# A change to a kernel

A Trainium2 kernel in raw Bass. Each change is traced through the code before it is run; then its result is given, and at the end why.

## The inputs

From the reference program:

~~~python
kernel_name = 'mk_prb_d2_jaxref_r8_62faa0'
~~~

The reference program's inputs, by name, type and shape:

~~~text
L0_attn_encoding: float32 [4, 1024, 128]
L0_attn_R: float32 [128, 128]
L0_ffn_gate_w: float32 [16, 128]
L0_ffn_w_gate: float32 [16, 128, 64]
L0_ffn_w_up: float32 [16, 128, 64]
L0_ffn_w_down: float32 [16, 64, 128]
L0_ffn_ws_gate: float32 [128, 64]
L0_ffn_ws_up: float32 [128, 64]
L0_ffn_ws_down: float32 [64, 128]
L1_attn_w_q: float32 [128, 128]
L1_attn_s_q: float32 []
L1_attn_b_q: float32 [128]
L1_attn_w_k: float32 [128, 128]
L1_attn_s_k: float32 []
L1_attn_b_k: float32 [128]
L1_attn_w_v: float32 [128, 128]
L1_attn_s_v: float32 []
L1_attn_b_v: float32 [128]
L1_attn_w_o: float32 [128, 128]
L1_attn_s_o: float32 []
L1_attn_b_o: float32 [128]
L1_ffn_g1: float32 [128]
L1_ffn_g2: float32 [128]
L1_ffn_w_down: float32 [128, 64]
L1_ffn_wq: float32 [64, 64]
L1_ffn_wk: float32 [64, 64]
L1_ffn_wv: float32 [64, 64]
L1_ffn_w_up: float32 [64, 128]
L1_ffn_router_w: float32 [128, 8]
L1_ffn_w1: float32 [8, 128, 256]
L1_ffn_w2: float32 [8, 256, 128]
L1_ffn_w3: float32 [8, 128, 256]
~~~

## The kernel

This version passes the check below. Parts that the changes do not touch are left out, as marked.

~~~python
from contextlib import ExitStack
import numpy as np
import concourse.bass as bass
from concourse import mybir
F32 = mybir.dt.float32
BF16 = mybir.dt.bfloat16
ALU = mybir.AluOpType
ACT = mybir.ActivationFunctionType
AX_X = mybir.AxisListType.X
P = 128
B, S, D = 4, 1024, 128
T = S // P
HALF = 512
HEADS = 16
PARTS = 3
HD = 8
HF = HD + 1
HDC = 4
HFC = HDC + 1
ROWS = PARTS * PARTS * HF
ROWSC = PARTS * PARTS * HFC
GH = 4
GROUPS = HEADS // GH
GR = GH * PARTS * HF
GRC = GH * PARTS * HFC
CW = P // GH
OC = GH * HF
MR = GH * PARTS
E0, M0 = 16, 64
E1, M1 = 8, 256
L = 64
C0 = (E0 + 1) * M0 // P + 1
C1 = E1 * M1 // P
CHUNKS = C0 + C1
STEPS = 2 * CHUNKS
EPS = 1e-5
ROUTE_SCALE = 2.5
ROUTE_EPS = 1e-20
NEG = -1e30
THETA = 10000.0
def constants():
# ... lines 42 to 68 left out
    rev0 = np.tile(E0 - np.arange(E0), (P, 1))
    rev1 = np.tile(E1 - np.arange(E1), (P, 1))
# ... lines 71 to 73 left out
    def __init__(self, eng, sem, base):
        self.eng, self.sem, self.base, self.n = eng, sem, base, 0
    def done(self, ins):
        ins.then_inc(self.sem, 1)
        self.n += 1
    def wait(self):
        self.eng.wait_ge(self.sem, self.base + self.n)
def build(nc, h):
    with ExitStack() as ctx:
        def sb(name, cols, dt=F32):
            return ctx.enter_context(nc.sbuf_tensor(name, [P, cols], dt))
        def sem(name):
            return ctx.enter_context(nc.semaphore(name))
# ... lines 87 to 91 left out
        for _ in range(4):
            picks.append(const_b[:, at:at + GH * P])
            at += GH * P
        pick_q, pick_k, pick_qc, pick_kc = picks
# ... lines 96 to 143 left out
        nmax0 = sb("nmax0", T)
        sum0 = sb("sum0", T)
        rsum = sb("rsum", T)
        routes = sb("routes", T * PARTS * CW, BF16)
        slot = lambda n: buf[:, n * S:(n + 1) * S]
        p0 = [slot(0), slot(1)]
        pT0 = slot(2)
        encR = slot(3)
        sg = [slot(4)[:, 0:HALF], slot(4)[:, HALF:]]
        gu = [slot(5)[:, 0:HALF], slot(5)[:, HALF:]]
        hid = [slot(6)[:, 0:HALF], slot(6)[:, HALF:]]
        yT = slot(7)
        routeT = slot(3)[:, 0:HALF].bitcast(BF16)
        rest = slot(0)
        small = slot(1)[:, 0:6 * T * E0]
        spin_a, spin_b = slot(1), slot(2)
        cT, qk_c, turned = slot(3), slot(4), slot(5)
        q_turn = slot(6)[0:GR, 0:HALF].bitcast(BF16)
        k_turn = slot(6)[0:GR, HALF:].bitcast(BF16)
        q_tok, k_tok, v_tok = (qkv[:, n * S:(n + 1) * S] for n in range(3))
        heads_out, heads_outT = q_tok, k_tok
        heads_c = v_tok[:, 0:T * L]
        heads_cT = v_tok[0:L, :]
        mT = k_tok[:, 0:HALF].bitcast(BF16)
        v_c = k_tok[:, HALF:]
        q_parts_c, k_parts_c = x_b[:].bitcast(BF16), xnT[:].bitcast(BF16)
        PC = T * GROUPS * GRC
        qpc = q_parts_c[:, 0:PC].rearrange("p (n a d) -> p n a d", a=PARTS, d=HFC)
        kpc = k_parts_c[:, 0:PC].rearrange("p (n a d) -> p n a d", a=PARTS, d=HFC)
        q_turn_c, k_turn_c = q_parts[0:GR, 0:S], q_parts[0:GR, S:2 * S]
        qp = q_parts[:].rearrange("p (n a d) -> p n a d", a=PARTS, d=HF)
        kp = k_parts[:].rearrange("p (n a d) -> p n a d", a=PARTS, d=HF)
        v_st = v_ones[:].rearrange("p (k j c) -> p k j c", j=GH, c=CW)
        mp = m_parts[:].rearrange("p (t j a) -> p t j a", a=PARTS, j=GH)
        rt = routes[:].rearrange("p (t a e) -> p t a e", a=PARTS, e=CW)
        ps = [ctx.enter_context(nc.psum_tensor(f"ps{n}", [P, S], F32)) for n in range(4)]
        names = """weights_in x_in out_stored setup_done var_ready std_ready tok_ready tokT_psum tokT_ready
        encr_psum encr_ready s0_psum max0_ready p0_ready pt_psum pt_ready o0_psum o0_used
        logit_psum shift1_ready e_ready route_ready rt_psum rt_ready gu_psum sg_ready gu_ready hid_ready down_done
        y_ready ytok_psum x1_ready qkv_psum qkv_used ct_psum ct_ready qkv_c_psum parts_ready parts_c_ready
        stack_psum stack_ready qc_psum qc_ready kc_psum kc_ready
        s_psum max_done m_steps m_split mt_psum mt_ready m_rows st_psum st_psum_causal p_ready p_ready_causal pv_done o_evac ot_psum
        norm_done v_staged proj_psum dve_steps rsum_done""".split()
        s = {n: sem(n) for n in names}
        block = ctx.enter_context(nc.Block())
        N_WEIGHTS = 21
        LOADED = 16 * N_WEIGHTS
        CREDIT = 2
        DVE_STEPS = 166
        M_STEPS = 5
        QKV_C_BANKS = (2, 3, 6, 7)
        PIECES = [[(j, t, half, lo, min(lo + HALF, (t + 1) * P if causal else S))
                   for j in range(GH) for t in range(T) for half, lo in enumerate(range(0, (t + 1) * P if causal else S, HALF))]
                  for causal in (False, True)]
        UNITS = [[(kc, j, max(kc * P, half * HALF) if causal else half * HALF, (half + 1) * HALF)
                  for kc in range(T) for j in range(GH) for half in range(2) if not (causal and kc * P >= (half + 1) * HALF)]
                 for causal in (False, True)]
        NP, NU = [len(p) for p in PIECES], [len(u) for u in UNITS]
        UNIT_BANKS, PIECE_BANKS = (0, 1, 2), (6, 7)
        LAST_BANKS = UNIT_BANKS + PIECE_BANKS
        SIDE_BANK = 3
        EARLY = 6
        def bank(n):
            return ps[n // 2][:, n % 2 * HALF:(n % 2 + 1) * HALF]
        def banks_of_units(kind, last):
            return LAST_BANKS if kind == 1 and last else UNIT_BANKS
        def piece_bank(kind, i):
            if kind == 1 or i < EARLY:
                return bank(PIECE_BANKS[i % 2]), 2
            return bank(((SIDE_BANK,) + PIECE_BANKS)[i % 3]), 3
        def side_bank(g, side):
            return bank(PIECE_BANKS[0] if (g, side) == (0, "k") else SIDE_BANK)
        TURNS = 2 * GH + 1
        def plan(kind, g):
            todo = [[] for _ in range(NU[kind])]
            def spread(items, lo, hi):
                for k, item in enumerate(items):
                    todo[lo + k * (hi - lo) // len(items)].append(item)
            if (kind, g) != (0, 0):
                spread([("values", 0), ("values", 1)], 1, 3)
                spread([("outputs", 0), ("outputs", 1)], 6, 8)
            stacks = {(0, 3): ((0, 8, 22), (1, 22, 61)), (1, 0): ((2, 8, 44),), (1, 1): ((3, 8, 44),)}
            for group, lo, hi in stacks.get((kind, g), ()):
                spread([("stack", group, m, side) for m in range(TURNS) for side in "qk"], lo, hi)
            if kind == 0:
                lo, hi, after = (2, 58, 0) if g < GROUPS - 1 else (23, 57, 1)
            else:
                lo, hi, after = 2, 41, 1
            if (kind, g) != (1, GROUPS - 1):
                spread([("piece", i) for i in range(NP[after])], lo, hi)
                todo[hi + 1].append(("maxima", 0))
            return todo
        ST_PSUM, P_READY = ("st_psum", "st_psum_causal"), ("p_ready", "p_ready_causal")
        def pieces_before(b, kind, g):
            return b * GROUPS * sum(NP) + kind * GROUPS * NP[0] + g * NP[kind]
        @block.sync
        def _(sp):
            loads = [(const_b[:], h["const_b"]), (const_f[:], h["const_f"]), (R_w[:], h["R"]), (gate0[:], h["gate0"]),
                     (wg0[:], h["wg0"]), (wu0[:], h["wu0"]), (wd0[:, 0:(C0 - 1) * D], h["wd0a"]), (wd0[0:M0, (C0 - 1) * D:], h["wd0b"]),
                     (wqkv[:], h["wqkv"]), (wo[:], h["wo"]), (scale4[:], h["scale4"].partition_broadcast(P)),
                     (bias4[:], h["bias4"].partition_broadcast(P)), (g1[:], h["g1"]), (g2[:], h["g2"].partition_broadcast(P)),
                     (w_down[:], h["w_down"]), (wqkv1[0:L, :], h["wqkv1"]), (w_up[0:L, :], h["w_up"]), (router[:], h["router"]),
                     (wg1[:], h["wg1"]), (wu1[:], h["wu1"]), (wd1[:], h["wd1"])]
            x_view = h["x"].rearrange("b (t p) d -> b p t d", p=P)
            out_view = h["out"].rearrange("b (t p) d -> b p t d", p=P)
            sp.dma_start(x_b[:].rearrange("p (t d) -> p t d", d=D), x_view[0]).then_inc(s["x_in"], 16)
            assert len(loads) == N_WEIGHTS
            for dst, src in loads:
                sp.dma_start(dst, src).then_inc(s["weights_in"], 16)
            def store(b):
                sp.wait_ge(s["x1_ready"], 2 * b + 2)
                sp.dma_start(out_view[bass.ds(b, 1)].rearrange("b p t d -> (b p) t d"),
                             res[:].rearrange("p (t d) -> p t d", d=D)).then_inc(s["out_stored"], 16)
            def max_rows(b):
                for kind, features in enumerate((HF, HFC)):
                    a = 2 * b + kind
                    with sp.Fori(0, GROUPS) as g:
                        sp.wait_ge(s["mt_ready"], a * GROUPS + g + 1)
                        for j in range(GH):
                            rows = slice(features - 1, features + 2 * PARTS * features, PARTS * features)
                            sp.dma_start(qT[rows, bass.ds((g * GH + j) * S, S)], mT[j * PARTS:(j + 1) * PARTS, :]).then_inc(s["m_rows"], 16)
            with sp.Fori(0, B - 1) as b:
                max_rows(b)
                sp.wait_ge(s["qc_psum"], (b + 1) * GROUPS * TURNS)
                sp.dma_start(x_b[:].rearrange("p (t d) -> p t d", d=D),
                             x_view[bass.ds(b + 1, 1)].rearrange("b p t d -> (b p) t d")).then_inc(s["x_in"], 16)
                store(b)
            max_rows(B - 1)
            store(B - 1)
            sp.wait_ge(s["out_stored"], 16 * B + 16)
        @block.gpsimd
        def _(pool):
            with pool.Fori(0, B) as b:
                for kind, (ready, values, hd) in enumerate((("parts_ready", v_tok, HD), ("parts_c_ready", v_c, HDC))):
                    a = 2 * b + kind
                    with pool.Fori(0, GROUPS) as g:
                        pool.wait_ge(s[ready], b + 1)
                        pool.wait_ge(s["pv_done"], CREDIT + (a * GROUPS + g) * T)
                        pool.tensor_copy(v_st[:, :, :, 0:hd], values.rearrange("p (t n) -> p t n", t=T)
                                         [:, :, bass.ds(g * GH * hd, GH * hd)].rearrange("p t (j c) -> p t j c", c=hd)).then_inc(s["v_staged"], 1)
        @block.vector
        def _(dve):
            dve.memset(v_ones[:], 0.0).then_inc(s["max_done"], CREDIT)
            dve.memset(routes[:], 0.0).then_inc(s["pv_done"], CREDIT)
            dve.memset(kp[:, :, 1:, HD:HF], 0.0).then_inc(s["norm_done"], CREDIT)
            dve.memset(kp[:, :, 0, HD:HF], 1.0).then_inc(s["kc_ready"], CREDIT)
            dve.memset(tops[:, 0:T], 0.0).then_inc(s["out_stored"], 16)
            dve.memset(tops[:, T:], 0.0).then_inc(s["stack_ready"], CREDIT)
            dve.wait_ge(s["max_done"], CREDIT)
            dve.wait_ge(s["pv_done"], CREDIT)
            dve.memset(rt[:, :, 0, E0:E0 + 1], 1.0).then_inc(s["setup_done"], 1)
            dve.memset(v_st[:, :, :, HD:HF], 1.0).then_inc(s["setup_done"], 1)
            dve.wait_ge(s["weights_in"], LOADED)
            dve.tensor_scalar(w_down[:], w_down[:], g1[:, 0:1], None, ALU.mult).then_inc(s["setup_done"], 1)
            def tiles(ap):
                return ap.rearrange("p (t c) -> p t c", t=T)
            with dve.Fori(0, B) as b:
# ... lines 301 to 317 left out
                def inverse_deviation(n):
                    dve.wait_ge(s["std_ready"], 4 * b + n + 1)
                    st.done(dve.reciprocal(rstd[:], var[:]))
                    st.wait()
                def layernorm(src, n):
                    statistics(src)
                    dve.tensor_scalar(var[:], variances, EPS, None, ALU.add).then_inc(s["var_ready"], 1)
                    inverse_deviation(n)
                    for t in range(T):
                        ins = dve.tensor_scalar(xn[:, t * D:(t + 1) * D], src[:, t * D:(t + 1) * D], means[:, t:t + 1],
                                                rstd[:, t:t + 1], ALU.subtract, ALU.mult)
                    ins.then_inc(s["tok_ready"], 1)
# ... lines 330 to 336 left out
                    def best(src, value, hot):
                        st.done(dve.tensor_reduce(value, src, AX_X, ALU.max))
                        st.wait()
                        st.done(dve.tensor_tensor(eq, src, wide(value), ALU.is_equal))
                        st.wait()
                        st.done(dve.tensor_tensor(key, eq, order, ALU.mult))
                        st.wait()
                        st.done(dve.tensor_reduce(col(4), key, AX_X, ALU.max))
                        st.wait()
                        st.done(dve.tensor_tensor(hot, key, wide(col(4)), ALU.is_equal))
                        st.wait()
# ... lines 348 to 369 left out
                def mixture(base, chunks, hid_rows):
                    for n in range(2 * chunks):
                        k = STEPS * b + base + n
                        m = hid_rows(n % chunks)
                        dve.wait_ge(s["sg_ready"], k + 1)
                        dve.tensor_tensor(gu[n % 2][0:m, :], sg[n % 2][0:m, :], ps[n % 2][0:m, HALF:], ALU.mult).then_inc(s["gu_ready"], 1)
                        if base + n >= 2:
                            dve.wait_ge(s["down_done"], k - 1)
                        dve.wait_ge(s["gu_ready"], k + 1)
                        dve.tensor_tensor(hid[n % 2][0:m, :], gu[n % 2][0:m, :], ps[3][0:m, (n % 2) * HALF:(n % 2 + 1) * HALF],
                                          ALU.mult).then_inc(s["hid_ready"], 1)
                def split(src_of, parts):
# ... lines 382 to 393 left out
                    return ins
                def piece(kind, g, i):
                    j, t, half, lo, hi = PIECES[kind][i]
                    dve.wait_ge(s["s_psum"], pieces_before(b, kind, g) + i + 1)
                    dve.tensor_reduce(nm[:, half, t, j:j + 1], piece_bank(kind, i)[0][:, 0:hi - lo],
                                      AX_X, ALU.max, negate=True).then_inc(s["max_done"], 1)
                nm = nmax[:].rearrange("p (h t j) -> p h t j", h=2, j=GH)
                def maxima(kind, g):
                    G = (2 * b + kind) * GROUPS + g
                    ms = Steps(dve, s["m_steps"], G * M_STEPS)
                    dve.wait_ge(s["max_done"], CREDIT + pieces_before(b, kind, g) + NP[kind])
                    m, r = nm[:, 0], m_rest[:].rearrange("p (t j) -> p t j", j=GH)
                    two = T // 2 if kind == 1 else 0
                    ms.done(dve.tensor_tensor(m[:, two:], m[:, two:], nm[:, 1, two:], ALU.min))
                    ms.wait()
# ... lines 409 to 418 left out
                    dve.wait_ge(s["mt_psum"], G + 1)
                    dve.tensor_copy(mT[0:MR, :], piece_bank(kind, NP[kind])[0][0:MR, :].bitcast(BF16)).then_inc(s["mt_ready"], 1)
                def stack_keys(g, m):
                    dve.wait_ge(s["kc_psum"], (b * GROUPS + g) * TURNS + m + 1)
                    if m == 0:
                        dst, src = k_turn_c, side_bank(g, "k")[0:GR, :].bitcast(BF16)
                    else:
                        at = g * GH * S + (m - 1) * HALF
                        dst, src = kT[:, at:at + HALF], side_bank(g, "k")
                    dve.tensor_scalar(dst, src, 1.0, None, ALU.mult).then_inc(s["kc_ready"], 1)
                def beside(kind, g, step):
                    G = (2 * b + kind) * GROUPS + g
                    after, later = (kind, g + 1) if step < GROUPS - 1 else (1, 0)
                    for what, *how in sum(plan(kind, step), []):
                        if what == "piece":
                            piece(after, later, how[0])
                        elif what == "maxima":
                            maxima(after, later)
                        elif what == "stack" and how[2] == "k":
                            stack_keys(how[0], how[1])
                        elif what == "outputs" and how[0] == 1:
                            outputs(G - 1, *((g - 1, kind) if step > 0 else (GROUPS - 1, 0)))
                def attentions():
                    for i in range(NP[0]):
                        piece(0, 0, i)
                    maxima(0, 0)
                    beside(0, 0, 0)
                    with dve.Fori(1, GROUPS - 1) as g:
                        beside(0, g, 1)
                    beside(0, GROUPS - 1, GROUPS - 1)
                    for g in range(GROUPS):
                        beside(1, g, g)
                    outputs((2 * b + 2) * GROUPS - 1, GROUPS - 1, 1)
                def outputs(G, g, kind):
                    hd, dst = ((HD, heads_out), (HDC, heads_c))[kind]
                    dve.wait_ge(s["ot_psum"], G + 1)
                    o = bank(SIDE_BANK)[:, 0:T * OC].rearrange("p (t j c) -> p t j c", j=GH, c=HF)
                    inv = rsum_g[:].rearrange("p (t j) -> p t j", j=GH)
                    dve.reciprocal(inv, o[:, :, :, HD]).then_inc(s["rsum_done"], 1)
                    dve.wait_ge(s["rsum_done"], G + 1)
                    dst = tiles(dst)[:, :, bass.ds(g * GH * hd, GH * hd)].rearrange("p t (j d) -> p t j d", d=hd)
                    dve.tensor_tensor(dst, o[:, :, :, 0:hd], inv.unsqueeze(3).to_broadcast([P, T, GH, hd]), ALU.mult).then_inc(s["norm_done"], 1)
# ... lines 461 to 481 left out
                top2(score.rearrange("p (t e) -> p t e", e=E0), E0, rev0, ROUTE_SCALE, ROUTE_EPS)
                mixture(0, C0, lambda c: P if c < C0 - 1 else M0)
                dve.wait_ge(s["ytok_psum"], 2 * b + 1)
                dve.wait_ge(s["o0_used"], b * T + T)
# ... lines 486 to 489 left out
                for t in range(T):
                    dve.wait_ge(s["qkv_psum"], T * b + t + 1)
                    for n, dst in enumerate((q_tok, k_tok, v_tok)):
                        ins = dve.scalar_tensor_tensor(dst[:, t * D:(t + 1) * D], bank(t % 2)[:, n * D:(n + 1) * D], scale4[:, n:n + 1],
                                                       bias4[:, n * D:(n + 1) * D], ALU.mult, ALU.add)
# ... lines 495 to 500 left out
                def rms(src, n):
                    statistics(src)
                    st.done(dve.tensor_tensor(var[:], means, means, ALU.mult))
                    st.wait()
                    dve.scalar_tensor_tensor(var[:], var[:], EPS, variances, ALU.add, ALU.add).then_inc(s["var_ready"], 1)
                    inverse_deviation(n)
# ... lines 507 to 522 left out
                over = lambda c: c.unsqueeze(2).to_broadcast([P, T, 2 * HEADS, 2])
                for out_half, (first, second, op) in enumerate(((cos, sin, ALU.subtract), (sin, cos, ALU.add))):
                    st.done(dve.tensor_tensor(left4, pairs[:, :, :, :, 0], over(first), ALU.mult))
                    st.done(dve.tensor_tensor(right4, pairs[:, :, :, :, 1], over(second), ALU.mult))
                    st.wait()
# ... lines 528 to 555 left out
                st.wait()
                dve.tensor_tensor(z, logits, wide1(tops[:, 0:T]), ALU.subtract).then_inc(s["shift1_ready"], 1)
                dve.wait_ge(s["e_ready"], 2 * b + 2)
                st.done(dve.tensor_reduce(tops[:, T:2 * T], z, AX_X, ALU.add))
                st.wait()
                st.done(dve.reciprocal(tops[:, 0:T], tops[:, T:2 * T]))
                st.wait()
                st.done(dve.tensor_tensor(prob, z, wide1(tops[:, 0:T]), ALU.mult))
                st.wait()
                top2(prob, E1, rev1, 1.0, 0.0)
                mixture(2 * C0, C1, lambda c: P)
                dve.wait_ge(s["ytok_psum"], 2 * b + 2)
                dve.tensor_tensor(res[:], x1[:], ps[0][:], ALU.add).then_inc(s["x1_ready"], 1)
                assert st.n == DVE_STEPS, st.n
        @block.scalar
        def _(act):
            act.wait_ge(s["weights_in"], LOADED)
            with act.Fori(0, B) as b:
                def root(n):
                    act.wait_ge(s["var_ready"], 4 * b + n + 1)
                    act.activation(var[:], var[:], ACT.Sqrt).then_inc(s["std_ready"], 1)
                def evacuate(n, dst, rows=P):
                    act.wait_ge(s["tokT_psum"], 5 * b + n + 1)
                    act.activation(dst[0:rows, :], ps[0][0:rows, :], ACT.Copy).then_inc(s["tokT_ready"], 1)
                def mixture(base, chunks, hid_rows):
                    for n in range(2 * chunks):
                        m = hid_rows(n % chunks)
                        act.wait_ge(s["gu_psum"], STEPS * b + base + n + 1)
                        act.activation(sg[n % 2][0:m, :], ps[n % 2][0:m, 0:HALF], ACT.Silu).then_inc(s["sg_ready"], 1)
                def leave(n):
                    act.wait_ge(s["down_done"], STEPS * b + (2 * C0, STEPS)[n])
                    act.activation(yT, ps[2][:], ACT.Copy).then_inc(s["y_ready"], 1)
                def routes_out(n):
                    act.wait_ge(s["rt_psum"], 2 * b + n + 1)
                    act.activation(routeT[0:PARTS * CW, :], ps[3][0:PARTS * CW, HALF:].bitcast(BF16), ACT.Copy).then_inc(s["rt_ready"], 1)
                def stacks(g):
                    for n in range(2 + 2 * GH):
                        act.wait_ge(s["stack_psum"], (b * GROUPS + g) * (2 + 2 * GH) + n + 1)
                        src = ps[n % 2 * 2]
                        if n < 2:
                            act.activation((q_turn, k_turn)[n], src[0:GR, 0:HALF].bitcast(BF16), ACT.Copy).then_inc(s["stack_ready"], 1)
                        else:
                            act.activation((qT, kT)[n % 2][:, bass.ds((g * GH + n // 2 - 1) * S, S)], src[:],
                                           ACT.Copy).then_inc(s["stack_ready"], 1)
                def stack_queries(g, m):
                    act.wait_ge(s["qc_psum"], (b * GROUPS + g) * TURNS + m + 1)
                    if m == 0:
                        dst, src = q_turn_c, bank(SIDE_BANK)[0:GR, :].bitcast(BF16)
                    else:
                        at = g * GH * S + (m - 1) * HALF
                        dst, src = qT[:, at:at + HALF], bank(SIDE_BANK)
                    act.activation(dst, src, ACT.Copy).then_inc(s["qc_ready"], 1)
                def outputs(G):
                    act.wait_ge(s["pv_done"], CREDIT + (G + 1) * T)
                    act.activation(o_sb[:], ps[2][:], ACT.Copy).then_inc(s["o_evac"], 1)
                def group(kind, g, step):
                    G = (2 * b + kind) * GROUPS + g
                    first = (b * GROUPS + g) * NU[kind]
                    todo = plan(kind, step)
                    banks = banks_of_units(kind, step == GROUPS - 1)
                    for i, (kc, j, lo, hi) in enumerate(UNITS[kind]):
                        if i == 4 and (kind, step) != (0, 0):
                            outputs(G - 1)
                        for what, *how in todo[i]:
                            if what == "stack" and how[2] == "q":
                                stack_queries(how[0], how[1])
                        act.wait_ge(s[ST_PSUM[kind]], first + i + 1)
                        if j == 0:
                            act.wait_ge(s["pv_done"], CREDIT + G * T + kc - 1)
                        act.activation(slot(kc % 2 * GH + j)[:, lo:hi], bank(banks[i % len(banks)])[:, 0:hi - lo], ACT.Exp,
                                       scale=SCALES[kind]).then_inc(s[P_READY[kind]], 1)
                SCALES = float(1.0 / np.sqrt(np.float32(HD))), float(1.0 / np.sqrt(np.float32(HDC)))
                def attentions():
                    group(0, 0, 0)
                    with act.Fori(1, GROUPS - 1) as g:
                        group(0, g, 1)
                    group(0, GROUPS - 1, GROUPS - 1)
                    for g in range(GROUPS):
                        group(1, g, g)
                    outputs((2 * b + 2) * GROUPS - 1)
                root(0)
                evacuate(0, xnT)
                act.wait_ge(s["encr_psum"], b + 1)
                act.activation(encR, ps[1][:], ACT.Copy).then_inc(s["encr_ready"], 1)
                for t in range(T):
                    act.wait_ge(s["max0_ready"], b * T + t + 1)
                    if t >= 2:
                        act.wait_ge(s["pt_psum"], b * T + t - 1)
                    act.activation(p0[t % 2][:, 0:(t + 1) * P], ps[t % 2][:, 0:(t + 1) * P], ACT.Exp, bias=nmax0[:, t:t + 1],
                                   accum_out=sum0[:, t:t + 1]).then_inc(s["p0_ready"], 1)
                act.wait_ge(s["logit_psum"], 2 * b + 1)
                act.activation(small[:, 0:T * E0], ps[3][:, 0:T * E0], ACT.Exp, scale=-1.0).then_inc(s["e_ready"], 1)
                routes_out(0)
                mixture(0, C0, lambda c: P if c < C0 - 1 else M0)
                leave(0)
                root(1)
                evacuate(1, xnT)
                act.wait_ge(s["ct_psum"], b + 1)
                act.activation(cT[0:L, :], ps[2][0:L, :], ACT.Copy).then_inc(s["ct_ready"], 1)
                stacks(0)
                root(2)
                with act.Fori(1, GROUPS) as g:
                    stacks(g)
                attentions()
                evacuate(2, heads_outT)
                evacuate(3, heads_cT, L)
                root(3)
                evacuate(4, xnT)
                act.wait_ge(s["shift1_ready"], b + 1)
                act.activation(small[:, 0:T * E1], small[:, 0:T * E1], ACT.Exp).then_inc(s["e_ready"], 1)
                routes_out(1)
                mixture(2 * C0, C1, lambda c: P)
                leave(1)
        @block.tensor
        def _(pe):
            pe.wait_ge(s["weights_in"], LOADED)
            pe.wait_ge(s["setup_done"], 3)
            with pe.Fori(0, B) as b:
                def turn(n, src, width=D):
                    for t in range(T):
                        dst, tile = ps[0][0:width, t * P:(t + 1) * P], src[:, t * width:(t + 1) * width]
                        ins = pe.transpose(dst, tile, ident_f) if width == D else pe.matmul(dst, tile, ident_f, start=True, stop=True)
                    ins.then_inc(s["tokT_psum"], 1)
                def mixture(which, base, chunks, hid_rows, wg, wu, wd, spread, xT):
                    def down(n):
                        half, c = n // chunks, n % chunks
                        m = hid_rows(c)
                        pe.wait_ge(s["hid_ready"], STEPS * b + base + n + 1)
                        pe.matmul(ps[2][:, half * HALF:(half + 1) * HALF], wd[0:m, c * D:(c + 1) * D], hid[n % 2][0:m, :],
                                  start=c == 0, stop=c == chunks - 1).then_inc(s["down_done"], 1)
                    for n in range(2 * chunks):
# ... lines 687 to 692 left out
                        pe.matmul(ps[n % 2][0:m, HALF:], wu[:, c * P:c * P + m], xT[:, tok], start=True, stop=True)
                        pe.matmul(ps[3][0:m, (n % 2) * HALF:(n % 2 + 1) * HALF], spread(c, m), routeT[0:PARTS * CW, tok],
                                  start=True, stop=True).then_inc(s["gu_psum"], 1)
                        if n >= 1:
# ... lines 697 to 702 left out
                def routes_in(n):
                    pe.wait_ge(s["route_ready"], 2 * b + n + 1)
                    dst = ps[3][:, HALF:].bitcast(BF16)
                    for t in range(T):
                        ins = pe.transpose(dst[0:PARTS * CW, t * P:(t + 1) * P], routes[:, t * PARTS * CW:(t + 1) * PARTS * CW], ident_b)
                    ins.then_inc(s["rt_psum"], 1)
                    pe.wait_ge(s["rt_ready"], 2 * b + n + 1)
                def turn_parts(parts, g, rows, dst):
                    for t in range(T):
                        at = (t * GROUPS + g) * rows
                        ins = pe.transpose(dst[0:GR, t * P:(t + 1) * P], parts[:, at:at + GR], ident_b)
                    return ins
                def stacks(g, n):
                    pe.wait_ge(s["stack_ready"], (b * GROUPS + g) * (2 + 2 * GH) + n - 1 + CREDIT)
                    dst = ps[n % 2 * 2]
                    if n < 2:
                        ins = turn_parts((q_parts, k_parts)[n], g, GR, dst[:, 0:HALF].bitcast(BF16))
                    else:
                        j = n // 2 - 1
                        for half in range(2):
                            ins = pe.matmul(dst[:, half * HALF:(half + 1) * HALF], (pick_q, pick_k)[n % 2][0:GR, j * P:(j + 1) * P],
                                            (q_turn, k_turn)[n % 2][:, half * HALF:(half + 1) * HALF], start=True, stop=True)
                    ins.then_inc(s["stack_psum"], 1)
                def stacks_c(g, m, side):
                    count = (b * GROUPS + g) * TURNS + m
                    if side == "q":
                        if m >= 1 or g >= 1:
                            pe.wait_ge(s["qc_ready"], count)
                        if g >= 1:
                            pe.wait_ge(s["kc_ready"], count + CREDIT)
                        parts, pick, turned_parts, done = q_parts_c, pick_qc, q_turn_c, "qc_psum"
                    else:
                        if g >= 1:
                            pe.wait_ge(s["qc_ready"], count + 1)
                        else:
                            pe.wait_ge(s["kc_ready"], count + CREDIT)
                        parts, pick, turned_parts, done = k_parts_c, pick_kc, k_turn_c, "kc_psum"
                    if m == 0:
                        ins = turn_parts(parts, g, GRC, side_bank(g, side).bitcast(BF16))
                    else:
                        j, half = (m - 1) // 2, (m - 1) % 2
                        ins = pe.matmul(side_bank(g, side), pick[0:GR, j * P:(j + 1) * P],
                                        turned_parts[:, half * HALF:(half + 1) * HALF], start=True, stop=True)
                    ins.then_inc(s[done], 1)
                def head(stacked, g, j):
                    return stacked[:, bass.ds((g * GH + j) * S, S)]
                def piece(kind, g, i):
                    j, t, half, lo, hi = PIECES[kind][i]
                    n = hi - lo
                    dst, gone = piece_bank(kind, i)
                    if i >= gone and not (kind == 0 and i == EARLY):
                        pe.wait_ge(s["max_done"], CREDIT + pieces_before(b, kind, g) + i - gone + 1)
                    ins = pe.matmul(dst[:, 0:n], head(qT, g, j)[:, t * P:(t + 1) * P], head(kT, g, j)[:, lo:hi], start=True, stop=True)
                    if kind == 1 and hi == (t + 1) * P:
                        ins = pe.matmul(dst[:, n - P:n], ident_b, mask_q, start=False, stop=True, skip_group_check=True)
                    ins.then_inc(s["s_psum"], 1)
                def maxima(kind, g):
                    pe.wait_ge(s["m_split"], (2 * b + kind) * GROUPS + g + 1)
                    dst = piece_bank(kind, NP[kind])[0][0:MR, :].bitcast(BF16)
                    for t in range(T):
                        ins = pe.transpose(dst[:, t * P:(t + 1) * P], m_parts[:, t * MR:(t + 1) * MR], ident_b)
                    ins.then_inc(s["mt_psum"], 1)
                def scores(kind, g, i, banks):
                    kc, j, lo, hi = UNITS[kind][i]
                    dst = bank(banks[i % len(banks)])
                    if i >= len(banks):
                        pe.wait_ge(s[P_READY[kind]], (b * GROUPS + g) * NU[kind] + i - len(banks) + 1)
                    ins = pe.matmul(dst[:, 0:hi - lo], head(kT, g, j)[:, kc * P:(kc + 1) * P], head(qT, g, j)[:, lo:hi], start=True, stop=True)
                    if kind == 1 and lo == kc * P:
                        ins = pe.matmul(dst[:, 0:P], ident_b, mask_k, start=False, stop=True, skip_group_check=True)
                    ins.then_inc(s[ST_PSUM[kind]], 1)
                def values(kind, g, kc, half):
                    lo, hi = max(kc * P if kind == 1 else 0, half * HALF), (half + 1) * HALF
                    if lo >= hi:
                        return
                    if kc == 0 and half == 0:
                        pe.wait_ge(s["v_staged"], (2 * b + kind) * GROUPS + g + 1)
                    done = sum(unit[0] <= kc for unit in UNITS[kind])
                    pe.wait_ge(s[P_READY[kind]], (b * GROUPS + g) * NU[kind] + done)
                    for j in range(GH):
                        ins = pe.matmul(ps[2][CW * j:CW * (j + 1), lo:hi], v_st[:, kc, j, :], slot(kc % 2 * GH + j)[:, lo:hi],
                                        start=kc == 0, stop=kc == T - 1, skip_group_check=True)
                    if half == 1:
                        ins.then_inc(s["pv_done"], 1)
                def outputs(G, half):
                    if half == 0:
                        pe.wait_ge(s["norm_done"], CREDIT + G)
                        pe.wait_ge(s["o_evac"], G + 1)
                    for t in range(half * T // 2, (half + 1) * T // 2):
                        ins = pe.matmul(bank(SIDE_BANK)[:, OC * t:OC * (t + 1)], o_sb[:, t * P:(t + 1) * P], pick_o, start=True, stop=True)
                    if half == 1:
                        ins.then_inc(s["ot_psum"], 1)
                def group(kind, g, step):
                    G = (2 * b + kind) * GROUPS + g
                    after, later = (kind, g + 1) if step < GROUPS - 1 else (1, 0)
                    before = (kind, g - 1) if step > 0 else (0, GROUPS - 1)
                    todo = plan(kind, step)
                    banks = banks_of_units(kind, step == GROUPS - 1)
                    pe.wait_ge(s["m_rows"], 16 * GH * (G + 1))
                    for i, (kc, j, lo, hi) in enumerate(UNITS[kind]):
                        if i == 0 and (kind, step) != (0, 0):
                            pe.wait_ge(s[P_READY[before[0]]], (b * GROUPS + before[1] + 1) * NU[before[0]])
                        scores(kind, g, i, banks)
                        if kc >= 1 and hi == S and j % 2 == 1:
                            values(kind, g, kc - 1, j // 2)
                        for what, *how in todo[i]:
                            if what == "values":
                                values(*before, T - 1, how[0])
                            elif what == "outputs":
                                outputs(G - 1, how[0])
                            elif what == "stack":
                                if how[1:] == [0, "q"]:
                                    pe.wait_ge(s["norm_done"], CREDIT + G)
                                stacks_c(*how)
                            elif what == "piece":
                                if how[0] == 0 and after == 1:
                                    pe.wait_ge(s["qc_ready"], (b * GROUPS + later + 1) * TURNS)
                                    pe.wait_ge(s["kc_ready"], (b * GROUPS + later + 1) * TURNS + CREDIT)
                                if how[0] == EARLY and after == 0 and step > 0:
                                    pe.wait_ge(s["norm_done"], CREDIT + G)
                                piece(after, later, how[0])
                            else:
                                maxima(after, later)
                def attentions():
                    pe.wait_ge(s["parts_ready"], b + 1)
                    each = 2 + 2 * GH
                    for n in range(each):
                        stacks(0, n)
                    pe.wait_ge(s["stack_ready"], CREDIT + b * GROUPS * each + each)
                    pe.wait_ge(s["parts_c_ready"], b + 1)
                    out = each
                    for i in range(NP[0]):
                        piece(0, 0, i)
                        while out - each < (GROUPS - 1) * each * (i + 1) // NP[0]:
                            stacks(out // each, out % each)
                            out += 1
                    maxima(0, 0)
                    pe.wait_ge(s["stack_ready"], CREDIT + (b + 1) * GROUPS * each)
                    group(0, 0, 0)
                    with pe.Fori(1, GROUPS - 1) as g:
                        group(0, g, 1)
                    group(0, GROUPS - 1, GROUPS - 1)
                    for g in range(GROUPS):
                        group(1, g, g)
                    values(1, GROUPS - 1, T - 1, 0)
                    values(1, GROUPS - 1, T - 1, 1)
                pe.wait_ge(s["tok_ready"], 3 * b + 1)
                turn(0, xn)
                pe.wait_ge(s["tokT_ready"], 5 * b + 1)
                for half in range(2):
                    ins = pe.matmul(ps[1][:, half * HALF:(half + 1) * HALF], R_w[:], xnT[:, half * HALF:(half + 1) * HALF], start=True, stop=True)
                ins.then_inc(s["encr_psum"], 1)
                pe.wait_ge(s["encr_ready"], b + 1)
                def scores0(t):
                    if t >= 2:
                        pe.wait_ge(s["p0_ready"], b * T + t - 1)
                    keys = (t + 1) * P
                    for lo in range(0, keys, HALF):
                        hi = min(keys, lo + HALF)
                        pe.matmul(ps[t % 2][:, lo:hi], encR[:, t * P:(t + 1) * P], xnT[:, lo:hi], start=True, stop=True)
                    pe.matmul(ps[t % 2][:, t * P:keys], ident_b, mask_q, start=False, stop=True, skip_group_check=True).then_inc(s["s0_psum"], 1)
                scores0(0)
                for t in range(T):
                    if t + 1 < T:
                        scores0(t + 1)
                    pe.wait_ge(s["p0_ready"], b * T + t + 1)
                    if t >= 1:
                        pe.wait_ge(s["pt_ready"], b * T + t)
                    for j in range(t + 1):
                        ins = pe.transpose(ps[2][:, j * P:(j + 1) * P], p0[t % 2][:, j * P:(j + 1) * P], ident_f)
                    ins.then_inc(s["pt_psum"], 1)
                    pe.wait_ge(s["pt_ready"], b * T + t + 1)
                    if t >= 2:
                        pe.wait_ge(s["o0_used"], b * T + t - 1)
                    for j in range(t + 1):
                        ins = pe.matmul(ps[3][:, (t % 2) * HALF:(t % 2) * HALF + D], pT0[:, j * P:(j + 1) * P], xn[:, j * D:(j + 1) * D],
                                        start=j == 0, stop=j == t)
# ... lines 880 to 884 left out
                routes_in(0)
                mixture(0, 0, C0, lambda c: P if c < C0 - 1 else M0, wg0, wu0, wd0,
                        lambda c, m: sel0[0:PARTS * CW, c * P:c * P + m], xnT)
                pe.wait_ge(s["tok_ready"], 3 * b + 2)
# ... lines 889 to 903 left out
                turn(2, heads_out)
                outputs((2 * b + 2) * GROUPS - 1, 0)
                outputs((2 * b + 2) * GROUPS - 1, 1)
                pe.wait_ge(s["tokT_ready"], 5 * b + 3)
                for t in range(T):
# ... lines 909 to 924 left out
def kernel(**inputs):
# ... lines 926 to 929 left out
    cb, cf = constants()
    side = lambda w: w.transpose(1, 0, 2).reshape(w.shape[1], -1)
    rows = lambda w: w.reshape(-1, P, D).transpose(1, 0, 2).reshape(P, -1)
    a = {
        "const_b": cb.astype(ml_dtypes.bfloat16), "const_f": cf,
        "x": i["L0_attn_encoding"], "R": i["L0_attn_R"], "gate0": i["L0_ffn_gate_w"].T,
        "wg0": np.concatenate([side(i["L0_ffn_w_gate"]), i["L0_ffn_ws_gate"]], axis=1),
        "wu0": np.concatenate([side(i["L0_ffn_w_up"]), i["L0_ffn_ws_up"]], axis=1),
        "wd0a": rows(i["L0_ffn_w_down"].reshape(-1, D)), "wd0b": i["L0_ffn_ws_down"],
        "wqkv": np.concatenate([i[f"L1_attn_w_{n}"].T for n in "qkv"], axis=1), "wo": i["L1_attn_w_o"].T,
        "scale4": np.stack([i[f"L1_attn_s_{n}"].reshape(()) for n in "qkvo"]),
        "bias4": np.concatenate([i[f"L1_attn_b_{n}"] for n in "qkvo"]),
        "g1": i["L1_ffn_g1"].reshape(D, 1), "g2": i["L1_ffn_g2"],
        "w_down": i["L1_ffn_w_down"], "wqkv1": np.concatenate([i[f"L1_ffn_w{n}"] for n in "qkv"], axis=1),
        "w_up": i["L1_ffn_w_up"], "router": i["L1_ffn_router_w"],
        "wg1": side(i["L1_ffn_w1"]), "wu1": side(i["L1_ffn_w3"]), "wd1": rows(i["L1_ffn_w2"].reshape(-1, D)),
    }
    nc = bacc.Bacc("TRN2", target_bir_lowering=False, num_devices=1)
    arrays, h = {}, {}
    for name, v in a.items():
        v = np.ascontiguousarray(v)
        arrays[f"in_{name}"] = v
        h[name] = nc.dram_tensor(f"in_{name}", v.shape, mybir.dt.from_np(v.dtype), kind="ExternalInput").ap()
    h["out"] = nc.dram_tensor("out_0", (B, S, D), F32, kind="ExternalOutput").ap()
# ... lines 954 to 957 left out
~~~

## The check

Each version is built for the chip and then run in the instruction-level simulator with its race detector on. The run must end, and the outputs must be finite and agree with the reference within bounds. A version can fail by a data race, a semaphore race, a deadlock, NaN or inf, wrong values, a read of memory that it has not written, or a refusal by the build. The simulator fills memory that was never written with NaN and refuses most reads of bytes that still belong to an earlier tile.

## Change 1, to the kernel above

~~~diff
--- before.py
+++ after.py
@@ -202,7 +202,7 @@
         UNIT_BANKS, PIECE_BANKS = (0, 1, 2), (6, 7)
         LAST_BANKS = UNIT_BANKS + PIECE_BANKS
         SIDE_BANK = 3
-        EARLY = 6
+        PRELUDE, EARLY = 10, 12
         def bank(n):
             return ps[n // 2][:, n % 2 * HALF:(n % 2 + 1) * HALF]
         def banks_of_units(kind, last):
@@ -215,23 +215,29 @@
             return bank(PIECE_BANKS[0] if (g, side) == (0, "k") else SIDE_BANK)
         TURNS = 2 * GH + 1
         def plan(kind, g):
-            todo = [[] for _ in range(NU[kind])]
+            todo = [[] for _ in range(NU[kind] + 1)]
             def spread(items, lo, hi):
                 for k, item in enumerate(items):
                     todo[lo + k * (hi - lo) // len(items)].append(item)
-            if (kind, g) != (0, 0):
-                spread([("values", 0), ("values", 1)], 1, 3)
-                spread([("outputs", 0), ("outputs", 1)], 6, 8)
-            stacks = {(0, 3): ((0, 8, 22), (1, 22, 61)), (1, 0): ((2, 8, 44),), (1, 1): ((3, 8, 44),)}
-            for group, lo, hi in stacks.get((kind, g), ()):
-                spread([("stack", group, m, side) for m in range(TURNS) for side in "qk"], lo, hi)
-            if kind == 0:
-                lo, hi, after = (2, 58, 0) if g < GROUPS - 1 else (23, 57, 1)
+            first, last = (kind, g) == (0, 0), (kind, g) == (1, GROUPS - 1)
+            after = kind if g < GROUPS - 1 else 1
+            pieces = [] if last else [("piece", i) for i in range(NP[after])]
+            end = [("values", 0), ("values", 1), ("outputs", 0), ("outputs", 1)] if not first else []
+            if (kind, g) == (0, GROUPS - 1):
+                ahead = [("stack", 0, m, side) for m in range(TURNS) for side in "qk"]
+                todo[0] = end + ahead[:8]
+                spread(ahead[8:], 2, 14)
+                spread([("stack", 1, m, side) for m in range(TURNS) for side in "qk"], 15, 60)
+                spread(pieces, 15, 57)
+                todo[59].append(("maxima", 0))
             else:
-                lo, hi, after = 2, 41, 1
-            if (kind, g) != (1, GROUPS - 1):
-                spread([("piece", i) for i in range(NP[after])], lo, hi)
-                todo[hi + 1].append(("maxima", 0))
+                todo[0] = end[:1] + pieces[:2] + end[1:2] + pieces[2:6] + end[2:3] + pieces[6:8] + end[3:] + pieces[8:PRELUDE]
+                hi = (55, 41)[kind]
+                if kind == 1 and g < 2:
+                    spread([("stack", g + 2, m, side) for m in range(TURNS) for side in "qk"], 4, 44)
+                spread(pieces[PRELUDE:], 2, hi)
+                if pieces:
+                    todo[hi + 1].append(("maxima", 0))
             return todo
         ST_PSUM, P_READY = ("st_psum", "st_psum_causal"), ("p_ready", "p_ready_causal")
         def pieces_before(b, kind, g):
@@ -614,11 +620,11 @@
                     todo = plan(kind, step)
                     banks = banks_of_units(kind, step == GROUPS - 1)
                     for i, (kc, j, lo, hi) in enumerate(UNITS[kind]):
-                        if i == 4 and (kind, step) != (0, 0):
-                            outputs(G - 1)
                         for what, *how in todo[i]:
                             if what == "stack" and how[2] == "q":
                                 stack_queries(how[0], how[1])
+                            elif what == "outputs" and how[0] == 0:
+                                outputs(G - 1)
                         act.wait_ge(s[ST_PSUM[kind]], first + i + 1)
                         if j == 0:
                             act.wait_ge(s["pv_done"], CREDIT + G * T + kc - 1)
@@ -798,23 +804,28 @@
                     before = (kind, g - 1) if step > 0 else (0, GROUPS - 1)
                     todo = plan(kind, step)
                     banks = banks_of_units(kind, step == GROUPS - 1)
-                    pe.wait_ge(s["m_rows"], 16 * GH * (G + 1))
-                    for i, (kc, j, lo, hi) in enumerate(UNITS[kind]):
-                        if i == 0 and (kind, step) != (0, 0):
-                            pe.wait_ge(s[P_READY[before[0]]], (b * GROUPS + before[1] + 1) * NU[before[0]])
-                        scores(kind, g, i, banks)
-                        if kc >= 1 and hi == S and j % 2 == 1:
-                            values(kind, g, kc - 1, j // 2)
+                    for i in range(NU[kind] + 1):
+                        if i == 1:
+                            pe.wait_ge(s["m_rows"], 16 * GH * (G + 1))
+                        if i >= 1:
+                            kc, j, lo, hi = UNITS[kind][i - 1]
+                            scores(kind, g, i - 1, banks)
+                            if kc >= 1 and hi == S and j % 2 == 1:
+                                values(kind, g, kc - 1, j // 2)
                         for what, *how in todo[i]:
                             if what == "values":
                                 values(*before, T - 1, how[0])
                             elif what == "outputs":
                                 outputs(G - 1, how[0])
                             elif what == "stack":
+                                if how[:] == [0, 0, "k"]:
+                                    pe.wait_ge(s["mt_ready"], G + 1)
                                 if how[1:] == [0, "q"]:
                                     pe.wait_ge(s["norm_done"], CREDIT + G)
                                 stacks_c(*how)
                             elif what == "piece":
+                                if how[0] == 0:
+                                    pe.wait_ge(s["mt_ready"], G + 1)
                                 if how[0] == 0 and after == 1:
                                     pe.wait_ge(s["qc_ready"], (b * GROUPS + later + 1) * TURNS)
                                     pe.wait_ge(s["kc_ready"], (b * GROUPS + later + 1) * TURNS + CREDIT)
~~~

### Trace

1. The diff, hunk by hunk.
- `EARLY` goes 6 to 12 and `PRELUDE = 10` appears. This moves the piece index where kind 0 changes from banks 6/7 to banks 3/6/7.
- `plan` gets NU+1 lists. List 0 now holds the previous group's values and outputs (none in (0,0)) plus ten pieces (none in (1,3)), or, for (0,3), eight stack items. Stacks, pieces and maxima are respread.
- ACT: `outputs(G - 1)` moves from i == 4 to list 0 (`ps[2]`, `o_sb`, `pv_done`, `o_evac`).
- PE: list 0 runs before unit 0 and list i after unit i-1. The `m_rows` wait moves to i == 1, the `P_READY` wait is removed, and two `mt_ready` waits are added.

2. Sizes. NP[0] = 4·8·2 = 64 and NU[0] = 64. NP[1] = 4·(4+8) = 48 and NU[1] = 4·8+4·4 = 48. ACT enumerates lists 0..NU-1. The highest used lists are 59 for (0,3), 56 for other kind 0 groups, and 43 for kind 1 (stack k=17: 4+17·40//18 = 41; maxima 42). Nothing sits in list NU, so ACT drops no item. `pieces[10:]` gives 54 items over 2..54 and 38 items over 2..40, all in order and before maxima. All 64 or 48 pieces are present once.

3. Is the piece bank rotation sound with EARLY = 12? Pieces 10 and 11 use banks 6 and 7 with lag 2. Piece 12 is `i % 3 == 0`, bank 3, with no `max_done` wait. Piece 13 is bank 6 and waits for 13-3+1 = 11 reductions, so piece 10 is read. Piece 14, bank 7, waits for 12, covering piece 11. Piece 15, bank 3, waits for 13, covering piece 12. The last one, 63, is in bank 3 and waits for 61, covering piece 60. Maxima use index 64, 64 % 3 = 1, bank 6, after `m_split`, which follows all reductions. Sound.

4. Who clears bank 3 before piece 12? With step > 0 and after 0, `if how[0] == EARLY and after == 0 and step > 0` waits `norm_done` ≥ CREDIT+G, which is DVE's read of outputs(G-1). In (0,0) the last user is piece 63 of group 0, and PE's own `m_split` wait covers it.

5. Does piece 0 overwrite the transposed maxima in bank 6? It used to be protected by `m_rows`, now later. `if how[0] == 0: pe.wait_ge(s["mt_ready"], G + 1)` waits for the DVE copy of group G's maxima. In (0,0), G = 8b and maxima(0,0) raises the count to 8b+1. Bank 7's last piece was reduced before that too. In (0,3) the first bank 6 writer is stack (0,0,"k"), and `how[:] == [0, 0, "k"]` matches that list and waits likewise. Closed.

6. Is `mT` still protected from its DMA readers? Within a batch, the next copy into `mT` waits `mt_psum`, raised by PE maxima in list 42, 56 or 59, after the `m_rows` wait at i == 1. The DMAs of group G+1 start only after that copy, so `m_rows` at 64(G+1) can be met only by completed earlier transfers. Scores of unit 0 run after the wait, so they see the maxima rows. Early pieces read the columns of group g+1 while the DMAs write those of group g: disjoint.

7. The removed `P_READY` wait guarded banks 0, 1, 2 against ACT's last reads of the preceding group. List 0 contains `values(*before, T - 1, 0)` and half 1. For kind 0 both halves wait the full 64 units. For kind 1 half 0, lo = 896 ≥ 512 returns with no wait. Half 1 still runs, with done = 48, before unit 0, and the pieces between touch only banks 6/7. In group (1,3), units 3 and 4 enter banks 6 and 7: the maxima copy is covered by `m_rows`, the reductions by `m_split`. Closed.

8. `ps[2]` and `o_sb`. ACT's outputs(G-1) waits `pv_done` ≥ CREDIT+G·T, met by values half 1 in list 0. PE `outputs` half 0 waits `o_evac` ≥ G, and new values at kc = 0 are issued later, so the copy is finished. `o_sb` is rewritten only after that `pv_done`, whose matmul follows the readers in outputs(G-2); the Trainium skill's tensor engine page says MATMULs complete in program order. Slots: unit kc = 0 waits CREDIT+G·T-1, so kc = 6 of the preceding group has been read; kc = 1 waits for kc = 7.

9. Does outputs(G-1) overwrite unread bank 3 data? For kind 0, piece 63 is covered in step 4. In (1,0), the previous user is stack group 1, ending at list 15+17·45//18 = 57 of (0,3). PE reaches outputs 0 only after piece 0, which waits `qc_ready` and `kc_ready` for later = 1. In (1,1) and (1,2) the same holds for groups 2 and 3, placed at 4..41 of (1,0) and (1,1). In (1,3) there are no pieces, and `norm_done` covers the previous outputs.

10. Group (0,3): outputs, then q0, k0 up to q3, k3. q0 waits `norm_done` CREDIT+G, which DVE reaches because its order has outputs first. Each q waits `qc_ready`; ACT serves q0..q3 from list 0 before unit 0. Remaining stack 0 items are at 2..13. At 15, stack (1,0,q) precedes piece 0, and both need group 0's counts, (4b+1)·9. The last k of group 0 in bank 6 is read before piece 0 enters it. `qT`/`kT` group 0 and 1 columns have no kind 0 readers left.

11. Can the engines cycle? ACT takes list i after exp i-1, whose score PE issues before list i. PE's unit i needs exp i-3 (i-5 in (1,3)), placed before list i-2 is passed. DVE flattens the same plan: piece 0..7, outputs, piece 8, 9. PE issues outputs 1 after piece 7, and piece 8 needs reduction 6 only. ACT's wait for `pv_done` needs values half 1; pieces 0 and 1 before it need only `mt_ready` and older stack counts. No cycle appears.

12. Omitted parts of maxima and split are unchanged and partly unseen; the printed waits around them suffice. The piece counts keep the same cumulative order, and the DVE step count is not touched.

13. Forecast: the riskiest access is unit 0 writing bank 0 without the old `P_READY` wait, with kind 1 half 0 returning early; the wait inside `values` half 1 closes it. Early piece 0 into bank 6 is closed by `mt_ready`. No fault was found, and a pass is expected.

Verdict before the run: it passes the check (chance of passing: 90 in 100).

### Result

The version passed the check.

## Why change 1 passed

A near version deadlocked:

~~~text
DeadlockException: Deadlock detected!
simulate(): machine quiescent with 23 timeline(s) still parked — deadlock:
  core 0 I-11544: parked on SemWait { wait: SyncWait { sync_type: semaphore, id: 150, ant_name: Some("mt_ready"), wait_mode: sem_ge_reg, wait_value: None, wait_reg: Some("SP_tmp_152") }, receive_overhead_ns: 0 }
  core 0 I-11567: parked on SemWait { wait: SyncWait { sync_type: semaphore, id: 156, ant_name: Some("pv_done"), wait_mode: sem_ge_reg, wait_value: None, wait_reg: Some("Pool_tmp_393") }, receive_overhead_ns: 8 }
[cut]
~~~

From that version to this one:

~~~diff
--- before.py
+++ after.py
@@ -226,5 +226,5 @@
             if (kind, g) == (0, GROUPS - 1):
                 ahead = [("stack", 0, m, side) for m in range(TURNS) for side in "qk"]
-                todo[0] = end[:2] + ahead[:2] + end[2:] + ahead[2:8]
+                todo[0] = end + ahead[:8]
                 spread(ahead[8:], 2, 14)
                 spread([("stack", 1, m, side) for m in range(TURNS) for side in "qk"], 15, 60)
~~~

The easiest place to break is list 0 of group (0,3). There PE starts the stacked heads in the same bank (3) that holds the previous group's outputs. Before `stacks_c(0, 0, "q")`, PE executes `if how[1:] == [0, "q"]` and waits for `norm_done` ≥ CREDIT+G. DVE raises `norm_done` to that value in `outputs(G - 1, ...)`, which first waits for `ot_psum` ≥ G. Only half 1 of PE's own `outputs(G-1)` increments that. The line `todo[0] = end + ahead[:8]` issues both output halves first, so the wait can be met and bank 3 has been read before the stack transposes overwrite it.

The near version used `end[:2] + ahead[:2] + end[2:] + ahead[2:8]`. PE reached the q stack before either output half. It would then wait on DVE's `norm_done`. DVE, following the same list, would wait first in `stack_keys` for `kc_psum` and later in `outputs` for `ot_psum`, and PE issues the work for both behind its own wait. The printed entries, SP on `mt_ready` and Pool on `pv_done`, are likely downstream: both counts need PE to move on to later work. The message is cut before any PE entry, so the PE wait is derived from the code. The deciding rule, that an engine cannot pass its own wait to reach the work which satisfies it, comes from the code's in-order streams. The bank reuse in the other groups is ordered by waits such as those on `mt_ready`, `m_rows`, `m_split`, `max_done`, `norm_done`, `o_evac`, `qc_ready`, `kc_ready` and the `P_READY` waits.

The trace in hindsight. The forecast was right, and step 10 decided it: the q stack waits for `norm_done` CREDIT+G, reached "because its order has outputs first". Step 11 checked the other orders for a cycle.

False words:
- Step 2, "43 for kind 1": the highest used list is 42, the maxima at hi+1.
- Step 2, "38 items over 2..40": the last lands at 2+37·39//38 = 39.
- Step 10, "at 2..13": the last of ten items is at 2+9·12//10 = 12.
- Step 10, "Each q waits `qc_ready`": q0 of group 0 does not, since `if m >= 1 or g >= 1` skips that wait; it waits only for `norm_done`.

None changes the conclusion. Step 13 ranked the removed `P_READY` wait as riskiest, while the near version broke on the output and stack order. Step 12 leaned on omitted parts of maxima and split; the pass leaves no fault there in the simulator. Chip behaviour is not run.

To carry over. When work lists are regrouped so that a new user of a shared PSUM bank moves next to the old one, check that the engine issues the old work before its own wait on the consumer of that work.
